# A change to a kernel

A Trainium2 kernel in raw Bass. Each change is traced through the code before it is run; then its result is given, and at the end why.

## The inputs

From the reference program:

~~~python
kernel_name = 'mk_vit_tower_d1_tok_img1024_r4_37fb39'
~~~

The reference program's inputs, by name, type and shape:

~~~text
x: float32 [64, 3, 96, 96]
L0_tok_ln1_g: float32 [768]
L0_tok_ln1_b: float32 [768]
L0_tok_W_proj: float32 [768, 256]
L0_tok_b_proj: float32 [256]
L0_tok_ln2_g: float32 [256]
L0_tok_ln2_b: float32 [256]
L0_tok_cls_token: float32 [1, 1, 256]
L0_tok_pos_emb: float32 [1, 37, 256]
L0_attn_Wd_q_w: float32 [256, 128]
L0_attn_Wd_q_b: float32 [128]
L0_attn_Wu_q_w: float32 [128, 256]
L0_attn_Wu_q_b: float32 [256]
L0_attn_Wq_r_w: float32 [128, 256]
L0_attn_Wq_r_b: float32 [256]
L0_attn_Wk_r_w: float32 [256, 256]
L0_attn_Wk_r_b: float32 [256]
L0_attn_Wd_kv_w: float32 [256, 128]
L0_attn_Wd_kv_b: float32 [128]
L0_attn_Wu_k_w: float32 [128, 256]
L0_attn_Wu_k_b: float32 [256]
L0_attn_Wu_v_w: float32 [128, 256]
L0_attn_Wu_v_b: float32 [256]
L0_attn_Wo_w: float32 [256, 256]
L0_attn_Wo_b: float32 [256]
L0_ffn_Wr: float32 [256, 8]
L0_ffn_br: float32 [8]
L0_ffn_Wi: float32 [8, 256, 1024]
L0_ffn_bi: float32 [8, 1024]
L0_ffn_Wg: float32 [8, 256, 1024]
L0_ffn_bg: float32 [8, 1024]
L0_ffn_Wo: float32 [8, 1024, 256]
L0_ffn_bo: float32 [8, 256]
L0_ffn_gamma: float32 [8, 256]
L0_ffn_beta: float32 [8, 256]
~~~

## The kernel

This version passes the check below. Parts that the changes do not touch are left out, as marked.

~~~python
import concourse.bass as bass
from concourse import mybir
from contextlib import ExitStack
IMAGES, PATCHES, TOKENS, DIM = 64, 36, 37, 256
PATCH_DIM = 768
ALL_TOKENS = IMAGES * TOKENS
PER_GROUP = 3
GROUPS = -(-IMAGES // PER_GROUP)
ROWS = PER_GROUP * TOKENS
HEADS, HEAD_DIM = 16, 16
LATENT = 128
EXPERTS, TOP, FFN = 8, 2, 1024
SLOT = 128
X_BUFFERS = 8
CODE = 5
SLOTS = (ALL_TOKENS * TOP + EXPERTS * (SLOT - 1)) // SLOT
CHUNKS = 8
CHUNK = ALL_TOKENS // CHUNKS
CHUNK_IMAGES = CHUNK // TOKENS
# ... lines 20 to 34 stand in the diff
        start += w
    return out, start
# ... lines 37 to 43 stand in the diff
    cols, const_width = constant_columns()
    whole = ExitStack()
    with whole:
        def sb(name, shape, dt=f32, ctx=whole):
            return ctx.enter_context(nc.sbuf_tensor(name, shape, dt))
        def pb(name, shape, ctx, dt=f32):
            return ctx.enter_context(nc.psum_tensor(name, shape, dt))
        def sem(name):
            return whole.enter_context(nc.semaphore(name))
        const = sb("const", [128, const_width])
        def cst(which, p=128):
# ... lines 55 to 61 stand in the diff
        early = ExitStack()
        def eb(name, shape, dt=f32):
            return sb(name, shape, dt, early)
        resid = eb("resid", [ROWS, GROUPS * DIM])
# ... lines 66 to 73 left out
        wr_sb = eb("wr_sb", [128, 2, EXPERTS])
# ... lines 75 to 77 left out
        ln2_g, ln2_b, cls_row, b_proj, b_v, b_o = (rowb[:, i * DIM:(i + 1) * DIM] for i in range(6))
        b_router = rowb[:, 6 * DIM:6 * DIM + EXPERTS]
# ... lines 80 to 87 stand in the diff
        wproj_sb = ob("wproj_sb", [128, 6, DIM])
        bias_raw = ob("bias_raw", [128, BIAS_COLS])
# ... lines 90 to 103 left out
        ln_ve = ob("ln_ve", [ROWS, 2, 3])
        ln_sd = ob("ln_sd", [ROWS, 2, 3])
# ... lines 106 to 112 stand in the diff
        rot = sb("rot", [128, 2, 3, CHUNK], f32, two)
        two.close()
# ... lines 115 to 125 left out
        inv_sum = tb("inv_sum", [ROWS, 2, HEADS])
        att = tb("att", [ROWS, 2, DIM])
# ... lines 128 to 148 stand in the diff
        def lb(name, shape, dt=f32):
            return sb(name, shape, dt, late)
# ... lines 151 to 153 left out
        wo_hl = [lb(f"wo_{p}", [128, 2 * WSZ], f32r) for p in ("hi", "lo")]
        bias_sb = lb("bias_sb", [2, 2 * WSZ], f32r)
# ... lines 156 to 162 stand in the diff
        hid = lb("hid", [128, 2, 512])
        hidT = [lb(f"hidT_{p}", [128, 2, 8, 128], f32r) for p in ("hi", "lo")]
        y_res = lb("y_res", [128, DIM])
        y_norm = lb("y_norm", [128, 2, DIM])
# ... lines 167 to 173 stand in the diff
        y_int = lb("y_int", [128, 2], i32)
# ... lines 175 to 189 stand in the diff
        def need(eng, name, n):
            if isinstance(n, int) and n <= 0:
                return
            eng.wait_ge(S[name], n)
        def need_first(eng, name, n):
            if isinstance(n, int) and n <= 0:
                return
            eng.wait_ge(S[name], n)
            eng.nop(nofuse=True)
# ... lines 199 to 207 left out
        def slot_groups(eng, group, tail):
            group(0, 0, 4)
            with eng.Fori(0, (SLOTS - 4 - tail) // X_BUFFERS) as turn:
                group(turn * X_BUFFERS + 4, 4, X_BUFFERS)
            if tail:
                group(SLOTS - tail, 4, tail)
        def live(g):
            return not isinstance(g, int) or 0 <= g < GROUPS
        def rows_of(g):
            return images_of(g) * TOKENS
# ... lines 218 to 225 left out
        def _(sp):
# ... lines 227 to 247 left out
            def out_high(q):
                need(sp, "piece_hi", q + 1)
                sp.dma_start(weight_hi[ds(q * 128, 128), :], hi_piece[:, :].bitcast(f32)).then_inc(S["hi_stored"], 16)
            def out_low(q):
                need(sp, "piece_lo", 2 * q + 2)
                sp.dma_start(weight_lo[ds(q * 128, 128), :], lo_piece[:, :].bitcast(f32)).then_inc(S["lo_stored"], 16)
            def piece_in(q):
                need(sp, "piece_lo", 2 * q)
                sp.dma_start(raw_piece[:, :], expert_weights[ds(q * 128, 128), :]).then_inc(S["piece_loaded"], 16)
            def within(pair, lo, hi):
                return not isinstance(pair, int) or lo <= pair < hi
            sp.wait_ge(S["bias_c"], 2)
            sp.dma_start(bias_parts.rearrange("t (p n) -> p t n", n=BIAS_COLS), bias_hl[:, :, :].bitcast(f32)).then_inc(S["bias_stored"], 16)
            def phase1(s, par, pair):
                if not (isinstance(s, int) and (s < 2 or s >= GROUPS)):
                    load_x(s, par)
                if par == 1:
                    if within(pair, 1, PIECES_EARLY + 1):
                        out_high(pair - 1)
                    if within(pair, 0, PIECES_EARLY):
                        piece_in(pair)
# ... lines 269 to 281 stand in the diff
                    q, late = PIECES_EARLY + pair, PIECES - PIECES_EARLY
                    if within(pair, 1, late + 1):
# ... lines 284 to 289 left out
                if live(g):
                    n = rows_of(g)
                    need(sp, "resid_done", g + 1)
                    sp.dma_start(out[ds(g * ROWS, n), :], resid[0:n, ds(g * DIM, DIM)]).then_inc(S["resid_stored"], 16)
            sweep(sp, body=phase3, **P3)
            sp.wait_ge(S["hi_stored"], 16 * PIECES)
# ... lines 296 to 301 stand in the diff
                need(sp, "up_loaded", UP_LOADS * e)
                need(sp, "down_loaded", DOWN_LOADS * e)
                need(sp, "rows5_loaded", 16 * e)
                if e >= 2:
                    if e == 2:
                        sp.wait_ge(S["plan_ready"], 1)
# ... lines 308 to 310 left out
                def load_part(j, name):
                    q = 3 * e + j
                    for dst, src in zip((wi_hl, wg_hl, wo_hl)[j], (weight_hi, weight_lo)):
                        sp.dma_start(dst[:, to].bitcast(f32), src[q * 128:(q + 1) * 128, :]).then_inc(S[name], 16)
                load_part(0, "up_loaded")
                load_part(1, "up_loaded")
                if e == 0:
                    sp.wait_ge(S["route_in"], 1)
# ... lines 319 to 323 left out
                if e >= 2:
                    sp.wait_ge(S["y_out_ready"], done + 1)
                sp.dma_start(exp_rows[:, (e % 2) * 2 * DIM:(e % 2 + 1) * 2 * DIM],
# ... lines 327 to 337 stand in the diff
            pool.tensor_tensor(bias_hl[:, 1, :], bias_raw[:, :], bias_hl[:, 0, :].bitcast(f32), ALU.subtract).then_inc(S["bias_c"], 1)
            def split_piece(pair, base, limit, half):
# ... lines 340 to 346 left out
                pool.tensor_tensor(lo_piece[:, part], raw_piece[:, part], hi_piece[:, part].bitcast(f32), ALU.subtract).then_inc(S["piece_lo"], 1)
            def phase1(s, par, pair):
                g = s - 3
                if live(g):
# ... lines 351 to 355 left out
                    pool.tensor_tensor(here, here, add_rows[0:n, :], ALU.add).then_inc(S["resid_c"], 1)
# ... lines 357 to 359 left out
            pool.wait_ge(S["rows_loaded"], 16 * (2 + PER_GROUP))
            pool.wait_ge(S["setup_c"], 4)
# ... lines 362 to 368 stand in the diff
                    need_first(pool, "scores_ps", 2 * (s - 1))
                    k_src = kT[:, 0, ds(s * ROWS, m * TOKENS)].rearrange("p (i t) -> p i t", t=TOKENS)
                    pool.tensor_tensor(
                        k_blocks[:, par, 0, 0:m * HEAD_SPAN].rearrange("p (i h t) -> p i h t", i=m, h=8),
                        k_src.unsqueeze(2).broadcast_to([128, m, 8, TOKENS]),
                        cst(C_HEAD).unsqueeze(1).unsqueeze(3).broadcast_to([128, m, 8, TOKENS]), ALU.mult).then_inc(S["keys_ready"], 1)
                    need_first(pool, "v_ps", s - 1)
                    pool.tensor_copy(lat_g[:, par, 0:m * TOKENS], latT[:, ds(s * ROWS, m * TOKENS)]).then_inc(S["keys_ready"], 1)
                if par == 1:
# ... lines 378 to 395 stand in the diff
                need_first(pool, "y_scaled_c", 2 * j + 1)
# ... lines 397 to 412 stand in the diff
            A = act.activation
            def phase1(s, par, pair):
# ... lines 415 to 425 left out
                A(ln_sd[:, par, :], ln_ve[:, par, :], ACT.Sqrt).then_inc(S["std_ready"], 1)
                g = s - 5
                if live(g):
                    n = rows_of(g)
                    need(act, "x1T_ps", g + 1)
                    A(x1T[:, :, ds(g * ROWS, n)], bank[4][:, 0:2 * ROWS].rearrange("p (k n) -> p k n", k=2)[:, :, 0:n],
                      ACT.Copy).then_inc(S["x1T_ready"], 1)
# ... lines 433 to 449 left out
            def phase3(s, par, pair):
# ... lines 451 to 471 left out
                if live(s):
                    m = images_of(s)
                    need(act, "scores_ps", 2 * (s - 1))
                    A(q_pad[:, par, :, :].rearrange("p h (i w) -> p h i w", i=PER_GROUP)[:, :, 0:m, 0:TOKENS],
                      qT[:, :, ds(s * ROWS, m * TOKENS)].rearrange("p h (i t) -> p h i t", t=TOKENS), ACT.Copy).then_inc(S["queries_ready"], 1)
                    k_src = kT[:, 1, ds(s * ROWS, m * TOKENS)].rearrange("p (i t) -> p i t", t=TOKENS)
                    blocks = k_blocks[:, par, 1, 0:m * HEAD_SPAN].rearrange("p (i h t) -> p i h t", i=m, h=8)
                    for h in range(8):
                        ins = A(blocks[:, :, h, :], k_src, ACT.Copy, scale=cst(C_HEAD)[:, h:h + 1])
                    ins.then_inc(S["keys_act_ready"], 1)
# ... lines 482 to 501 stand in the diff
                A(xsT[0][:, par, :, :], bank[7][:, 0:256].rearrange("p (k n) -> p k n", k=2), ACT.Copy).then_inc(S["xs_hi"], 1)
            def gated(j, c):
                need(act, "ug_ps", 2 * j + c + 2)
                need(act, "hid_ready", 2 * (j - 1) + c + 1)
                A(act_u[:, c, :], bank[2 * c][:, :], ACT.Gelu).then_inc(S["gelu_c"], 1)
                A(act_g[:, c, :], bank[2 * c + 1][:, :], ACT.Tanh, scale=0.5).then_inc(S["gelu_c"], 1)
            def split_hidden(j, par, c):
                need(act, "hidT_ps", 2 * j + c + 1)
                need(act, "y_ps", j)
                A(hidT[0][:, par, 4 * c:4 * c + 4, :], bank[4 + c][:, :].rearrange("p (k n) -> p k n", k=4), ACT.Copy, scale=0.5).then_inc(S["hid_hi"], 1)
            def slot(j, buf, first, last):
# ... lines 513 to 515 left out
                    split_hidden(j - 1, 1 - par, 1)
                if not last:
# ... lines 518 to 531 stand in the diff
        @block.vector
        def _(v):
            v.memset(x_in[:, :, :], 0.0).then_inc(S["setup_done"], 1)
            v.memset(ln_mv[:, :, :, :], 1.0).then_inc(S["setup_c"], 1)
            v.wait_ge(S["const_loaded"], 16)
            v.wait_ge(S["rows_loaded"], 16 * (2 + PER_GROUP))
            is_patch, is_cls = cst(C_PATCH, ROWS)[:, 0:1], cst(C_PATCH, ROWS)[:, 1:2]
            v.tensor_scalar(mul_rows[:, :], ln2_g, is_patch, None, ALU.mult).then_inc(S["setup_c"], 1)
            v.scalar_tensor_tensor(tmp_rows[:, :], ln2_b, is_patch, pos_sb[:, :], ALU.mult, ALU.add).then_inc(S["setup_c"], 1)
            v.wait_ge(S["setup_c"], 3)
            v.scalar_tensor_tensor(add_rows[:, :], cls_row, is_cls, tmp_rows[:, :], ALU.mult, ALU.add).then_inc(S["setup_c"], 1)
            def round_piece(pair, base, limit):
# ... lines 544 to 548 left out
                v.tensor_copy(hi_piece[:, :], raw_piece[:, :]).then_inc(S["piece_hi"], 1)
# ... lines 550 to 616 left out
            v.wait_ge(S["weights_loaded"], 16 * 6)
            def phase2(c, par, pair):
                for j in range(4):
# ... lines 620 to 629 left out
                    v.scalar_tensor_tensor(im(t[0]), im(ps[0]), colb[:, bcol:bcol + 1], table[0], ALU.add, ALU.mult).then_inc(S["rope_c"], 1)
                    v.scalar_tensor_tensor(im(t[1]), im(ps[1]), colb[:, bcol + 2:bcol + 3], table[1], ALU.add, ALU.mult).then_inc(S["rope_c"], 1)
                    need(v, "rope_c", tri * 4 + 1)
                    v.scalar_tensor_tensor(t[2], ps[2], colb[:, bcol + 4:bcol + 5], t[0], ALU.add, ALU.add).then_inc(S["rope_c"], 1)
                    need(v, "rope_c", tri * 4 + 3)
                    v.tensor_tensor((qT if q else kT)[:, half, ds(c * CHUNK, CHUNK)], t[2], t[1], ALU.add).then_inc(S["rope_c"], 1)
# ... lines 636 to 642 stand in the diff
            def copy_round(g, gp, r):
                n = rows_of(g)
# ... lines 645 to 701 left out
            def step(ins):
                count[0] += 1
                ins.then_inc(S["route_c"], 1)
                v.wait_ge(S["route_c"], count[0])
# ... lines 706 to 709 left out
            ins.then_inc(S["ln4_c"], 1)
            v.wait_ge(S["ln4_c"], GROUPS + 1)
            v.tensor_scalar(sc4[:, 0, :], mv4[:, :, 1], 1e-5, None, ALU.add).then_inc(S["ln4_c"], 1)
            v.wait_ge(S["sd4_ready"], 1)
            step(v.reciprocal(sc4[:, 2, :], sc4[:, 1, :]))
            step(v.tensor_tensor(sc4[:, 3, :], sc4[:, 2, :], sc4[:, 2, :], ALU.mult))
            step(v.tensor_tensor(sc4[:, 4, :], sc4[:, 3, :], sc4[:, 0, :], ALU.mult))
            step(v.tensor_scalar(sc4[:, 5, :], sc4[:, 4, :], -0.5, 1.5, ALU.mult, ALU.add))
# ... lines 718 to 732 stand in the diff
                                 bank[2][0:ROWS, 0:full].rearrange("p (g e) -> p g e", e=EXPERTS),
# ... lines 734 to 736 left out
            v.tensor_tensor(L(1), L(0), per_token(sm[0]), ALU.subtract).then_inc(S["route_in"], 1)
            v.wait_ge(S["exp4_ready"], 1)
# ... lines 739 to 742 left out
            def pick(src, best, sel, a, b):
# ... lines 744 to 747 left out
                step(v.tensor_tensor(sel, L(b), per_token(sm[3]), ALU.is_equal))
# ... lines 749 to 799 stand in the diff
                v.wait_ge(S["code_c"], i + 1)
                ahead = CODE - 2 - i
                lo, hi = max(0, -ahead), SLOTS - max(0, ahead)
                if i == 0:
                    v.tensor_copy(code[:, 0, lo:hi], smap_sum[:, lo + ahead:hi + ahead]).then_inc(S["code_c"], 1)
                else:
                    v.scalar_tensor_tensor(code[:, i, lo:hi], code[:, i - 1, lo:hi], float(EXPERTS), smap_sum[:, lo + ahead:hi + ahead],
                                           ALU.mult, ALU.add).then_inc(S["code_c"], 1)
# ... lines 808 to 814 stand in the diff
            v.memset(hid[0:2, 0, 0:128], 1.0).then_inc(S["ones_ready"], 1)
# ... lines 816 to 823 left out
            def gate(j, c):
                need(v, "gelu_c", 4 * j + 2 * c + 2)
                need(v, "hidT_ps", 2 * (j - 1) + c + 1)
                v.scalar_tensor_tensor(hid[:, c, :], act_g[:, c, :], 1.0, act_u[:, c, :], ALU.add, ALU.mult).then_inc(S["hid_ready"], 1)
# ... lines 828 to 876 left out
            def group(j, buf, count):
# ... lines 878 to 887 left out
        def _(pe):
            mm, tr = pe.matmul, pe.transpose
# ... lines 890 to 944 left out
            def phase3(s, par, pair):
# ... lines 946 to 990 left out
                if live(gb):
                    n, gp = rows_of(gb), 1 - par
                    need(pe, "v_ready", gb)
                    mm(bank[4][0:n, 0:DIM], lat_g[:, gp, 0:n], wvo_sb[:, 0, :], start=True, stop=True).then_inc(S["v_ps"], 1)
# ... lines 995 to 1008 left out
                    values_round(3)
# ... lines 1010 to 1036 stand in the diff
                need(pe, f"xs_loaded{buf}", (j - buf) * (16 // X_BUFFERS) + 16)
                need(pe, "xs_lo", j)
# ... lines 1039 to 1041 left out
            def up(j, par, c, e, w0):
# ... lines 1043 to 1046 left out
                for t, w in enumerate((wi_hl, wg_hl)):
                    dst = bank[2 * c + t][:, :]
                    mm(dst, ones2[:, :], bias_sb[:, ds(w0 + t * FFN + c * 512, 512)], start=True, stop=False)
                    for k in range(2):
                        at = ds(w0 + k * FFN + c * 512, 512)
# ... lines 1052 to 1061 left out
            def down(j, par, e):
# ... lines 1063 to 1067 left out
                for k in range(8):
                    at = ds(w0 + k * DIM, DIM)
# ... lines 1070 to 1088 left out
            def group(j, buf, count):
# ... lines 1090 to 1100 left out
def kernel(**inputs):
# ... lines 1102 to 1108 left out
    cols, width = constant_columns()
    consts = np.zeros((128, width), np.float32)
    p = np.arange(128)[:, None]
    def put(which, a):
        lo, hi = cols[which]
        consts[:, lo:hi] = np.broadcast_to(a, (128, hi - lo))
# ... lines 1115 to 1120 left out
    put(C_RANK, np.tile(EXPERTS - np.arange(EXPERTS), GROUPS)[None])
    put(C_VALID, p + ROWS * np.arange(GROUPS)[None] < ALL_TOKENS)
# ... lines 1123 to 1130 stand in the diff
    sign = np.tile(np.array([-1.0, 1.0], np.float32), half)[:, None]
    rope = np.stack([np.repeat(np.cos(angle).T, 2, axis=0), np.repeat(np.sin(angle).T, 2, axis=0) * sign]).astype(np.float32)
# ... lines 1133 to 1161 left out
    arrays = {k: np.ascontiguousarray(t) for k, t in arrays.items()}
    f32 = mybir.dt.float32
# ... lines 1164 to 1170 stand in the diff
    build(nc, **args)
    r = run(nc, [arrays], core_ids=[0])
    return r.results[0]["out"][:ALL_TOKENS].reshape(IMAGES, TOKENS, DIM)
~~~

## The check

Each version is built for the chip and then run in the instruction-level simulator with its race detector on. The run must end, and the outputs must be finite and agree with the reference within bounds. A version can fail by a data race, a semaphore race, a deadlock, NaN or inf, wrong values, a read of memory that it has not written, or a refusal by the build. The simulator fills memory that was never written with NaN and refuses most reads of bytes that still belong to an earlier tile. The race detector takes semaphore waits and drains, with what follows from them, as order. Queue order serves between TensorE's matmuls and transposes, except in the row-tile case below; on another engine it does not order a compute instruction's write after an earlier compute instruction's read, whatever the distance. It also counts as data races, when nothing orders them, two engines on one PSUM bank and 32-partition quadrant, reads included; two matmuls from different row tiles of one tiling mode into one bank and quadrant; and two Pool instructions in which different Q7 cores both read or both write the same 16 partitions, the cores being counted from each operand's start partition. A wait on an engine's compute instruction covers its earlier compute instructions. Most reads of SBUF or PSUM bytes last written under another tensor's name are refused, padding included.

## Change 1, to the kernel above

~~~diff
--- before.py
+++ after.py
@@ -20,15 +20,13 @@
 SCORE_SCALE = float(1.0 / (HEADS + 2 * LATENT) ** 0.5)
 HEAD_SPAN = TOKENS * (HEADS // 2)
 ROUND = 4
-ROW_TOKEN, ROW_WEIGHT = DIM, DIM + 1
-ROW = DIM + 1 + EXPERTS
 PIECE = 2 * FFN
 PIECES = 3 * EXPERTS
 PIECES_EARLY = 12
 BIAS_COLS = EXPERTS * (2 * FFN + DIM) // 128
-C_IDENT, C_BEFORE, C_ONES, C_HEAD, C_IMAGE, C_PATCH, C_RANK, C_VALID, C_THRESH, C_SLOTNO, C_NOT_IMAGE, C_TOKEN, C_PAD = range(13)
+C_IDENT, C_BEFORE, C_ONES, C_HEAD, C_IMAGE, C_PATCH, C_RANK, C_VALID, C_THRESH, C_SLOTNO, C_NOT_IMAGE, C_TOKEN, C_PAD, C_ROW = range(14)
 def constant_columns():
-    widths = [128, ROWS, ROWS, 8, 3, 2, GROUPS * 8, GROUPS, 8 * 19, SLOTS * 8, 3, GROUPS, 1]
+    widths = [128, ROWS, ROWS, 8, 3, 2, GROUPS * 8, GROUPS, 8 * 19, SLOTS * 8, 3, GROUPS, 1, 128]
     start, out = 0, []
     for w in widths:
         out.append((start, start + w))
@@ -37,7 +35,7 @@
 def images_of(g):
     return IMAGES - PER_GROUP * (GROUPS - 1) if isinstance(g, int) and g == GROUPS - 1 else PER_GROUP
 def build(nc, patches, consts, w_proj, rows_pack, pos, wd, wq, wk, wv_o, cols_pack, rope, w_router,
-          expert_weights, expert_bias, expert_rows, out, slots_in, bias_parts, weight_hi, weight_lo):
+          expert_weights, expert_bias, expert_rows, out, x2_rows, bias_parts, weight_hi, weight_lo):
     f32, f32r, i32 = mybir.dt.float32, mybir.dt.float32r, mybir.dt.int32
     ALU, ACT, AX = mybir.AluOpType, mybir.ActivationFunctionType, mybir.AxisListType
     ds = bass.ds
@@ -55,7 +53,8 @@
             a, b = cols[which]
             return const[0:p, a:b]
         ident = cst(C_IDENT)
-        choice_row = sb("choice_row", [ROWS, TOP, GROUPS], i32)
+        slot_token = sb("slot_token", [128, SLOTS], i32)
+        slot_weight = sb("slot_weight", [128, SLOTS])
         slot_expert = sb("slot_expert", [1, SLOTS], i32)
         tiles_done = sb("tiles_done", [1, EXPERTS], i32)
         slot_code = sb("slot_code", [1, SLOTS], i32)
@@ -80,8 +79,10 @@
         pos_sb = eb("pos_sb", [ROWS, DIM])
         ln4_stats = eb("ln4_stats", [ROWS, GROUPS, 6])
         raw_piece = eb("raw_piece", [128, PIECE])
-        hi_piece = eb("hi_piece", [128, PIECE], f32r)
-        lo_piece = eb("lo_piece", [128, PIECE], f32r)
+        no_rows = eb("no_rows", [128, DIM])
+        splitting = ExitStack()
+        hi_piece = sb("hi_piece", [128, PIECE], f32r, splitting)
+        lo_piece = sb("lo_piece", [128, PIECE], f32r, splitting)
         one = ExitStack()
         def ob(name, shape, dt=f32):
             return sb(name, shape, dt, one)
@@ -106,7 +107,6 @@
         ln_r0 = ob("ln_r0", [ROWS, 2, 3])
         ln_t = ob("ln_t", [ROWS, 2, 3, 3])
         ln_rs = ob("ln_rs", [ROWS, 2, 3])
-        fill = ob("fill", [128, 4, ROW])
         one.close()
         two = ExitStack()
         ctq = sb("ctq", [128, 2, CHUNK], f32, two)
@@ -128,21 +128,32 @@
         attT = tb("attT", [128, 2, 2, ROWS])
         att_b = tb("att_b", [ROWS, 2, DIM])
         three.close()
+        splitting.close()
         four = ExitStack()
         def fb(name, shape, dt=f32):
             return sb(name, shape, dt, four)
-        x2 = fb("x2", [ROWS, GROUPS, ROW])
-        x2T = fb("x2T", [128, 2, 2, ROWS])
+        CHOICES = TOP * GROUPS
+        PER_TURN = CHOICES // 4
+        fb("kept_free", [128, 1024])
+        at_row = fb("at_row", [ROWS, 2, PER_TURN, 128])
+        in_slot = fb("in_slot", [ROWS, CHOICES, SLOTS])
+        x2T = fb("x2T", [128, 2, 4 * ROWS])
+        x2 = fb("x2", [ROWS, GROUPS, DIM])
         mv4 = fb("mv4", [ROWS, GROUPS, 2])
         sc4 = fb("sc4", [ROWS, 8, GROUPS])
         NE = GROUPS * EXPERTS
         lg = fb("lg", [ROWS, 16, NE])
-        small = fb("small", [ROWS, 12, GROUPS])
-        cnt = fb("cnt", [ROWS, 8, EXPERTS])
+        RUN_PAD = 16 * EXPERTS
+        running = fb("running", [ROWS, 2, RUN_PAD + NE])
+        small = fb("small", [ROWS, 9, TOP, GROUPS])
+        row_int = fb("row_int", [ROWS, 2, TOP, GROUPS], i32)
+        cnt = fb("cnt", [ROWS, 5, 4 + EXPERTS])
         over = fb("over", [ROWS, EXPERTS * 19])
         smap = fb("smap", [1, SLOTS * 8])
         smap_sum = fb("smap_sum", [1, SLOTS])
         code = fb("code", [1, CODE, SLOTS])
+        slot_values = fb("slot_values", [ROWS, CHOICES, 2, SLOTS])
+        empty = fb("empty", [128, 2, SLOTS])
         four.close()
         early.close()
         late = ExitStack()
@@ -156,7 +167,7 @@
         ones2 = lb("ones2", [2, 128], f32r)
         bias_out = lb("bias_out", [2, 2 * DIM], f32r)
         exp_rows = lb("exp_rows", [128, 2 * 2 * DIM])
-        xs = lb("xs", [128, X_BUFFERS, ROW])
+        xs = lb("xs", [128, X_BUFFERS, DIM])
         xsT = [lb(f"xsT_{p}", [128, 2, 2, 128], f32r) for p in ("hi", "lo")]
         act_u = lb("act_u", [128, 2, 512])
         act_g = lb("act_g", [128, 2, 512])
@@ -167,7 +178,7 @@
         y_scaled = lb("y_scaled", [128, DIM])
         y_shifted = lb("y_shifted", [128, DIM])
         y_out = lb("y_out", [128, 2, DIM])
-        y_token = lb("y_token", [128, 2, 1], i32)
+        x_token = lb("x_token", [128, X_BUFFERS, 1], i32)
         y_st = lb("y_st", [128, 6])
         y_mv = lb("y_mv", [128, 2])
         y_sc = lb("y_sc", [128, 12])
@@ -175,15 +186,15 @@
         late.close()
         bank = [pb(f"bank{i}", [128, 512], whole) for i in range(8)]
         S = {n: sem(n) for n in (
-            "const_loaded wproj_loaded rows_loaded weights_loaded piece_loaded piece_hi piece_lo hi_stored lo_stored fill_ready x_loaded0 x_loaded1 setup_done setup_c "
+            "const_loaded wproj_loaded rows_loaded weights_loaded piece_loaded piece_hi piece_lo hi_stored lo_stored zeroed x_loaded0 x_loaded1 setup_done setup_c "
             "ln1_c ln2_c ln3_c ln_c std_ready x_norm_ready xT_ps x_affT_ready z_ps z_norm_ready resid_c "
             "x1_ready x1T_ps x1T_ready "
             "lat_ps lat_ready rope_ps rope_c "
             "attn_zero keys_ready keys_act_ready queries_ready scores_ps v_ps v_ready max_c p_wide_ready "
             "pT_ps pT_act pT_dve pv_ps att_c attT_ps attT_ready proj_ps resid_done "
-            "ln4_c x2_ready x2T_ps x2T_ready logits_ps sd4_ready route_c route_ps route_in exp4_ready "
-            "bias_loaded bias_c bias_stored filled resid_stored "
-            "scattered plan_ready code_c "
+            "ln4_c x2_ready x2T_ps x2T_ready logits_ps sd4_ready route_c totals_ps earlier_ps route_in exp4_ready "
+            "bias_loaded bias_c bias_stored pad_stored resid_stored "
+            "x2_stored rank_c in_slot_c weights_in tokens_in at_row_c slots_ps slot_table_c plan_ready code_c token_c "
             "up_loaded down_loaded rows5_loaded ones_ready added "
             "" + " ".join(f"xs_loaded{i}" for i in range(X_BUFFERS)) + " xsT_ps xs_hi xs_lo ug_ps gelu_c hid_ready hidT_ps hid_hi hid_lo y_ps y_c y_norm_ready y_scaled_c y_out_ready ").split()}
         block = whole.enter_context(nc.Block())
@@ -269,13 +280,9 @@
                 elif within(pair, 2, PIECES_EARLY + 2):
                     out_low(pair - 2)
             sweep(sp, body=phase1, **P1)
-            sp.wait_ge(S["fill_ready"], 2)
-            per = 128 * 4
-            for i in range(SLOTS // 4):
-                sp.dma_start(slots_in[i * per:(i + 1) * per, :].rearrange("(s p) d -> p s d", p=128),
-                             fill[:, :, :]).then_inc(S["filled"], 16)
-            sp.dma_start(out[ALL_TOKENS:ALL_TOKENS + 128, :], fill[:, 0, 0:DIM]).then_inc(S["filled"], 16)
-            sp.wait_ge(S["filled"], 16 * (SLOTS // 4 + 1))
+            sp.wait_ge(S["zeroed"], 1)
+            sp.dma_start(out[ALL_TOKENS:ALL_TOKENS + 128, :], no_rows[:, :]).then_inc(S["pad_stored"], 16)
+            sp.dma_start(x2_rows[ALL_TOKENS:ALL_TOKENS + 128, :], no_rows[:, :]).then_inc(S["pad_stored"], 16)
             sp.wait_ge(S["bias_stored"], 16)
             def phase3(s, par, pair):
                 if par == 0:
@@ -296,6 +303,10 @@
             sp.wait_ge(S["lo_stored"], 16 * PIECES)
             sp.wait_ge(S["resid_stored"], 16 * GROUPS)
             sp.wait_ge(S["x2_ready"], GROUPS)
+            full, rest = ROWS * (GROUPS - 1), rows_of(GROUPS - 1)
+            sp.dma_start(x2_rows[0:full, :].rearrange("(g p) d -> p g d", p=ROWS), x2[:, 0:GROUPS - 1, :]).then_inc(S["x2_stored"], 16)
+            sp.dma_start(x2_rows[full:full + rest, :], x2[0:rest, GROUPS - 1, :]).then_inc(S["x2_stored"], 16)
+            sp.wait_ge(S["pad_stored"], 32)
             bias_up = bias_parts[:, 0:2 * EXPERTS * FFN].rearrange("t (w e n) -> t w e n", w=2, e=EXPERTS)
             bias_down = bias_parts[:, 2 * EXPERTS * FFN:].rearrange("t (e n) -> t e n", e=EXPERTS)
             for e in range(EXPERTS):
@@ -327,11 +338,7 @@
                              expert_rows[e, :].partition_broadcast(128)).then_inc(S["rows5_loaded"], 16)
         @block.gpsimd
         def _(pool):
-            pool.memset(fill[:, :, :], 0.0).then_inc(S["fill_ready"], 1)
-            pool.wait_ge(S["fill_ready"], 1)
-            pool.wait_ge(S["const_loaded"], 16)
-            pool.tensor_copy(fill[:, :, ROW_TOKEN:ROW_TOKEN + 1].bitcast(i32),
-                             cst(C_PAD).unsqueeze(1).broadcast_to([128, 4, 1])).then_inc(S["fill_ready"], 1)
+            pool.memset(no_rows[:, :], 0.0).then_inc(S["zeroed"], 1)
             pool.wait_ge(S["bias_loaded"], 16)
             pool.tensor_copy(bias_hl[:, 0, :], bias_raw[:, :]).then_inc(S["bias_c"], 1)
             pool.wait_ge(S["bias_c"], 1)
@@ -362,7 +369,6 @@
             sweep(pool, body=phase1, **P1)
             pool.wait_ge(S["rope_c"], 4 * 4 * CHUNKS)
             pool.wait_ge(S["lat_ready"], 2 * CHUNKS)
-            pool.wait_ge(S["filled"], 16 * (SLOTS // 4 + 1))
             def phase3(s, par, pair):
                 if live(s):
                     m = images_of(s)
@@ -378,18 +384,26 @@
                     for half in range(2):
                         split_piece(pair, PIECES_EARLY, PIECES, half)
             sweep(pool, body=phase3, **P3)
+            pool.wait_ge(S["in_slot_c"], 1)
+            pool.tensor_tensor(slot_values[:, :, 1, :], in_slot[:, :, :], small[:, 6, :, :].rearrange("p c g -> p (c g)").unsqueeze(2).broadcast_to(
+                [ROWS, CHOICES, SLOTS]), ALU.mult).then_inc(S["weights_in"], 1)
             pool.wait_ge(S["plan_ready"], 1)
-            for g in range(GROUPS):
-                n = rows_of(g)
-                for c in range(TOP):
-                    pool.indirect_dma_start(out=slots_in, out_offset=bass.IndirectOffsetOnAxis(ap=choice_row[0:n, c, g:g + 1], axis=0),
-                                            in_=x2[0:n, g, :], in_offset=None).then_inc(S["scattered"], 16)
+            pool.wait_ge(S["x2_stored"], 32)
+            pool.wait_ge(S["pad_stored"], 32)
             pool.wait_ge(S["resid_stored"], 16 * GROUPS)
             pool.sem_inc(S["y_out_ready"], 1)
+            def gather(j, buf):
+                pool.tensor_copy(x_token[:, buf, :], slot_token[:, ds(j, 1)]).then_inc(S["token_c"], 1)
+                need_first(pool, "token_c", j + 1)
+                pool.indirect_dma_start(out=xs[:, buf, :], out_offset=None, in_=x2_rows,
+                                        in_offset=bass.IndirectOffsetOnAxis(ap=x_token[:, buf, :], axis=0)).then_inc(S[f"xs_loaded{buf}"], 16)
             def add_slot(j, buf):
                 par = buf % 2
                 e = pool.value_load(slot_expert[0:1, ds(j, 1)], min_val=0, max_val=EXPERTS - 1)
                 row = (e % 2) * (2 * DIM)
+                if not (isinstance(j, int) and j + 4 >= SLOTS):
+                    need_first(pool, "added", 16 * (j - 3))
+                    gather(j + 4, (buf + 4) % X_BUFFERS)
                 need_first(pool, "rows5_loaded", e * 16 + 16)
                 need_first(pool, "y_norm_ready", j + 1)
                 pool.tensor_tensor(y_scaled[:, :], y_norm[:, par, :], exp_rows[:, ds(row, DIM)], ALU.mult).then_inc(S["y_scaled_c"], 1)
@@ -397,16 +411,17 @@
                 pool.tensor_tensor(y_shifted[:, :], y_scaled[:, :], exp_rows[:, ds(row + DIM, DIM)], ALU.add).then_inc(S["y_scaled_c"], 1)
                 need_first(pool, "y_scaled_c", 2 * j + 2)
                 need_first(pool, "added", 16 * j)
-                pool.tensor_copy(y_token[:, par, :], xs[:, buf, ROW_TOKEN:ROW_TOKEN + 1].bitcast(i32))
-                pool.tensor_tensor(y_out[:, par, :], y_shifted[:, :], xs[:, buf, ds(e + ROW_WEIGHT, 1)].broadcast_to([128, DIM]),
+                pool.tensor_tensor(y_out[:, par, :], y_shifted[:, :], slot_weight[:, ds(j, 1)].broadcast_to([128, DIM]),
                                    ALU.mult).then_inc(S["y_out_ready"], 1)
                 need_first(pool, "y_out_ready", j + 2)
-                pool.indirect_dma_start(out=out, out_offset=bass.IndirectOffsetOnAxis(ap=y_token[:, par, :], axis=0),
+                pool.indirect_dma_start(out=out, out_offset=bass.IndirectOffsetOnAxis(ap=x_token[:, buf, :], axis=0),
                                         in_=y_out[:, par, :], in_offset=None, compute_op=ALU.add).then_inc(S["added"], 16)
             def group(j, buf, count):
                 for k in range(count):
                     add_slot(j + k, (buf + k) % X_BUFFERS)
-            slot_groups(pool, group, tail=0)
+            for j in range(4):
+                gather(j, j)
+            slot_groups(pool, group, tail=8)
             pool.wait_ge(S["added"], 16 * SLOTS)
         @block.scalar
         def _(act):
@@ -482,20 +497,22 @@
             sweep(act, body=phase3, **P3)
             act.wait_ge(S["ln4_c"], GROUPS + 2)
             A(sc4[:, 1, :], sc4[:, 0, :], ACT.Sqrt).then_inc(S["sd4_ready"], 1)
-            for g in range(GROUPS):
-                n = rows_of(g)
-                need(act, "x2T_ps", g + 1)
-                need(act, "logits_ps", g - 1)
-                A(x2T[:, g % 2, :, 0:n], bank[g % 2][:, 0:2 * ROWS].rearrange("p (k n) -> p k n", k=2)[:, :, 0:n], ACT.Copy).then_inc(S["x2T_ready"], 1)
+            for pair in range(GROUPS // 2):
+                need(act, "x2T_ps", pair + 1)
+                need(act, "logits_ps", pair - 1)
+                n = rows_of(2 * pair + 1)
+                width = 2 * ROWS + n if n < ROWS else 4 * ROWS
+                ins = A(x2T[:, pair % 2, 0:width], bank[pair % 2][:, 0:width], ACT.Copy)
+                if n < ROWS:
+                    ins = A(x2T[:, pair % 2, 3 * ROWS:3 * ROWS + n], bank[pair % 2][:, 3 * ROWS:3 * ROWS + n], ACT.Copy)
+                ins.then_inc(S["x2T_ready"], 1)
             act.wait_ge(S["route_in"], 1)
             A(lg[:, 2, :], lg[:, 1, :], ACT.Exp).then_inc(S["exp4_ready"], 1)
-            act.wait_ge(S["scattered"], 16 * 2 * GROUPS)
+            act.wait_ge(S["x2_stored"], 32)
             act.wait_ge(S["hi_stored"], 16 * PIECES)
             act.wait_ge(S["lo_stored"], 16 * PIECES)
             act.wait_ge(S["resid_stored"], 16 * GROUPS)
             act.wait_ge(S["plan_ready"], 1)
-            def load_slot(j, buf):
-                act.dma_start(xs[:, buf, :], slots_in[ds(j * SLOT, SLOT), :]).then_inc(S[f"xs_loaded{buf}"], 16)
             def split_x(j, par):
                 need(act, "xsT_ps", j + 1)
                 need(act, "ug_ps", 2 * (j - 1) + 1)
@@ -518,14 +535,9 @@
                     split_x(j + 1, 1 - par)
                 gated(j, 1)
                 split_hidden(j, par, 0)
-                if not (isinstance(j, int) and j + 4 >= SLOTS):
-                    need(act, "y_out_ready", j - 2)
-                    load_slot(j + 4, (buf + 4) % X_BUFFERS)
             def group(j, buf, count):
                 for k in range(count):
                     slot(j + k, (buf + k) % X_BUFFERS, isinstance(j, int) and j + k == 0, isinstance(j, int) and j + k + 1 == SLOTS)
-            for j in range(4):
-                load_slot(j, j)
             split_x(0, 0)
             slot_groups(act, group, tail=8)
             split_hidden(SLOTS - 1, (SLOTS - 1) % 2, 1)
@@ -636,7 +648,6 @@
             sweep(v, body=phase2, **P2)
             v.wait_ge(S["rope_c"], 4 * 4 * CHUNKS)
             v.wait_ge(S["rope_ps"], 4 * CHUNKS)
-            v.wait_ge(S["filled"], 16 * (SLOTS // 4 + 1))
             v.memset(q_pad[:, :, :, :], 0.0).then_inc(S["attn_zero"], 1)
             v.memset(v_one[:, :, :, :], 1.0).then_inc(S["attn_zero"], 1)
             v.wait_ge(S["attn_zero"], 2)
@@ -718,15 +729,20 @@
             step(v.tensor_tensor(sc4[:, 6, :], sc4[:, 2, :], sc4[:, 5, :], ALU.mult))
             for g in range(GROUPS):
                 n = rows_of(g)
-                v.tensor_scalar(x2[0:n, g, 0:DIM], resid[0:n, g * DIM:(g + 1) * DIM], mv4[0:n, g, 0:1], sc4[0:n, 6, g:g + 1],
+                v.tensor_scalar(x2[0:n, g, :], resid[0:n, g * DIM:(g + 1) * DIM], mv4[0:n, g, 0:1], sc4[0:n, 6, g:g + 1],
                                 ALU.subtract, ALU.mult).then_inc(S["x2_ready"], 1)
             def L(i, n=ROWS):
                 return lg[0:n, i, :].rearrange("p (g e) -> p g e", e=EXPERTS)
             def per_token(x):
                 return x.unsqueeze(2).broadcast_to([ROWS, GROUPS, EXPERTS])
-            sm = [small[:, i, :] for i in range(12)]
+            sm = [small[:, 0, 0, :], small[:, 0, 1, :], small[:, 1, 0, :], small[:, 1, 1, :], small[:, 2, 0, :], small[:, 2, 1, :],
+                  small[:, 3, 0, :], small[:, 3, 1, :]]
+            choice_weight, valid_weight, choice_pos, choice_slot, choice_at = (small[:, i, :, :] for i in (5, 6, 4, 7, 8))
+            v.memset(running[:, :, 0:RUN_PAD], 0.0).then_inc(S["rank_c"], 1)
+            v.memset(cnt[:, :, 0:4], 0.0).then_inc(S["rank_c"], 1)
+            v.wait_ge(S["rank_c"], 2)
             step(v.memset(lg[:, 0, :], 0.0))
-            v.wait_ge(S["logits_ps"], GROUPS)
+            v.wait_ge(S["logits_ps"], GROUPS // 2)
             full = (GROUPS - 1) * EXPERTS
             rest = rows_of(GROUPS - 1)
             step(v.tensor_tensor(lg[:, 0, 0:full].rearrange("p (g e) -> p g e", e=EXPERTS),
@@ -749,51 +765,71 @@
             pick(L(3), sm[4], L(6), 4, 5)
             step(v.scalar_tensor_tensor(L(7), L(6), -2.0, L(3), ALU.mult, ALU.add))
             pick(L(7), sm[5], L(8), 4, 5)
+            step(v.tensor_tensor(L(9), L(6), L(8), ALU.add))
+            v.tensor_tensor(L(10), L(9), per_token(cst(C_VALID, ROWS)), ALU.mult).then_inc(S["route_in"], 1)
             step(v.tensor_tensor(sm[6], sm[4], sm[5], ALU.add))
             step(v.reciprocal(sm[7], sm[6]))
-            step(v.tensor_tensor(sm[10], sm[4], sm[7], ALU.mult))
-            step(v.tensor_tensor(sm[11], sm[5], sm[7], ALU.mult))
-            step(v.tensor_tensor(L(9), L(6), L(8), ALU.add))
-            v.tensor_tensor(L(10), L(9), per_token(cst(C_VALID, ROWS)), ALU.mult).then_inc(S["route_in"], 1)
-            step(v.tensor_tensor(L(4), L(6), per_token(sm[10]), ALU.mult))
-            step(v.tensor_tensor(L(5), L(8), per_token(sm[11]), ALU.mult))
-            step(v.tensor_tensor(x2[:, :, ROW_WEIGHT:ROW], L(4), L(5), ALU.add))
-            step(v.tensor_copy(x2[:, :, ROW_TOKEN:ROW_TOKEN + 1].bitcast(i32), cst(C_TOKEN, ROWS).unsqueeze(2)))
-            v.wait_ge(S["route_ps"], 1)
-            NEh = NE
-            step(v.tensor_copy(lg[:, 11, :], bank[3][0:ROWS, 0:NEh]))
-            step(v.tensor_copy(lg[:, 12, :], bank[4][0:ROWS, 0:NEh]))
-            src, dst, shift = 12, 13, 1
+            v.tensor_tensor(choice_weight[:, 0, :], sm[4], sm[7], ALU.mult)
+            step(v.tensor_tensor(choice_weight[:, 1, :], sm[5], sm[7], ALU.mult))
+            step(v.tensor_tensor(valid_weight, choice_weight, cst(C_VALID, ROWS).unsqueeze(1).broadcast_to([ROWS, TOP, GROUPS]), ALU.mult))
+            v.wait_ge(S["totals_ps"], 1)
+            step(v.tensor_copy(running[:, 0, RUN_PAD:], bank[4][0:ROWS, 0:NE]))
+            src, shift = 0, 1
             while shift < GROUPS:
-                w = shift * EXPERTS
-                step(v.tensor_copy(lg[:, dst, 0:w], lg[:, src, 0:w]))
-                step(v.tensor_tensor(lg[:, dst, w:], lg[:, src, w:], lg[:, src, 0:NE - w], ALU.add))
-                src, dst, shift = dst, src, shift * 2
-            step(v.tensor_tensor(lg[:, 14, EXPERTS:], lg[:, 11, EXPERTS:], lg[:, src, 0:NE - EXPERTS], ALU.add))
-            step(v.tensor_copy(lg[:, 14, 0:EXPERTS], lg[:, 11, 0:EXPERTS]))
-            total = lg[:, src, NE - EXPERTS:NE]
+                w = RUN_PAD - shift * EXPERTS
+                step(v.tensor_tensor(running[:, 1 - src, RUN_PAD:], running[:, src, RUN_PAD:], running[:, src, w:w + NE], ALU.add))
+                src, shift = 1 - src, shift * 2
+            v.wait_ge(S["earlier_ps"], 1)
+            w = RUN_PAD - EXPERTS
+            step(v.tensor_tensor(lg[:, 14, :], bank[3][0:ROWS, 0:NE], running[:, src, w:w + NE], ALU.add))
+            total = running[:, src, RUN_PAD + NE - EXPERTS:]
             over_v = over[:, :].rearrange("p (e t) -> p e t", e=EXPERTS)
             step(v.tensor_tensor(over_v, total.unsqueeze(2).broadcast_to([ROWS, EXPERTS, 19]),
                                  cst(C_THRESH, ROWS).rearrange("p (e t) -> p e t", e=EXPERTS), ALU.is_gt))
-            step(v.tensor_reduce(cnt[:, 0, :], over_v, AX.X, ALU.add))
-            a, b = 0, 1
+            step(v.tensor_reduce(cnt[:, 0, 4:], over_v, AX.X, ALU.add))
+            a = 0
             for shift in (1, 2, 4):
-                step(v.tensor_copy(cnt[:, b, 0:shift], cnt[:, a, 0:shift]))
-                step(v.tensor_tensor(cnt[:, b, shift:], cnt[:, a, shift:], cnt[:, a, 0:EXPERTS - shift], ALU.add))
-                a, b = b, b + 1
-            step(v.memset(cnt[:, 6, :], 0.0))
-            step(v.tensor_scalar(cnt[:, 6, 1:], cnt[:, a, 0:EXPERTS - 1], float(SLOT), None, ALU.mult))
-            step(v.tensor_tensor(L(15), L(14), cnt[:, 6, :].unsqueeze(1).broadcast_to([ROWS, GROUPS, EXPERTS]), ALU.add))
-            for c, sel in enumerate((6, 8)):
-                step(v.tensor_tensor(L(4), L(15), L(sel), ALU.mult))
-                step(v.tensor_reduce(sm[8 + c], L(4), AX.X, ALU.add))
-                step(v.tensor_copy(choice_row[:, c, :], sm[8 + c]))
+                step(v.tensor_tensor(cnt[:, a + 1, 4:], cnt[:, a, 4:], cnt[:, a, 4 - shift:4 - shift + EXPERTS], ALU.add))
+                a += 1
+            tiles = cnt[:, a, 4:]
+            step(v.tensor_scalar(cnt[:, 4, 4:], cnt[:, a, 3:3 + EXPERTS], float(SLOT), None, ALU.mult))
+            step(v.tensor_tensor(L(15), L(14), cnt[:, 4, 4:].unsqueeze(1).broadcast_to([ROWS, GROUPS, EXPERTS]), ALU.add))
+            v.tensor_tensor(L(4), L(15), L(6), ALU.mult)
+            step(v.tensor_tensor(L(5), L(15), L(8), ALU.mult))
+            v.tensor_reduce(choice_pos[:, 0, :], L(4), AX.X, ALU.add)
+            step(v.tensor_reduce(choice_pos[:, 1, :], L(5), AX.X, ALU.add))
+            step(v.tensor_copy(row_int[:, 0, :, :], choice_pos))
+            step(v.tensor_scalar(row_int[:, 1, :, :], row_int[:, 0, :, :], 7, None, ALU.logical_shift_right))
+            step(v.tensor_copy(choice_slot, row_int[:, 1, :, :]))
+            flat = "p c g -> p (c g)"
+            v.scalar_tensor_tensor(choice_at, choice_slot, -float(SLOT), choice_pos, ALU.mult, ALU.add).then_inc(S["rank_c"], 1)
+            v.wait_ge(S["rank_c"], 3)
+            v.wait_ge(S["hi_stored"], 16 * PIECES)
+            v.wait_ge(S["lo_stored"], 16 * PIECES)
+            v.tensor_tensor(in_slot[:, :, :], cst(C_SLOTNO, ROWS).rearrange("p (j e) -> p e j", e=8)[:, 0:1, :].broadcast_to([ROWS, CHOICES, SLOTS]),
+                            choice_slot.rearrange(flat).unsqueeze(2).broadcast_to([ROWS, CHOICES, SLOTS]), ALU.is_equal).then_inc(S["in_slot_c"], 1)
+            v.wait_ge(S["in_slot_c"], 1)
+            v.tensor_tensor(slot_values[:, :, 0, :].rearrange("p (c g) j -> p c g j", c=TOP), in_slot[:, :, :].rearrange("p (c g) j -> p c g j", c=TOP),
+                            cst(C_TOKEN, ROWS).unsqueeze(1).unsqueeze(3).broadcast_to([ROWS, TOP, GROUPS, SLOTS]), ALU.mult).then_inc(S["tokens_in"], 1)
+            for turn in range(4):
+                need(v, "slots_ps", turn - 1)
+                v.tensor_tensor(at_row[:, turn % 2, :, :], cst(C_ROW, ROWS).unsqueeze(1).broadcast_to([ROWS, PER_TURN, 128]),
+                                choice_at.rearrange(flat)[:, turn * PER_TURN:(turn + 1) * PER_TURN].unsqueeze(2).broadcast_to([ROWS, PER_TURN, 128]),
+                                ALU.is_equal).then_inc(S["at_row_c"], 1)
             step(v.tensor_tensor(smap[0:1, :].rearrange("p (j e) -> p j e", e=8),
                                  cst(C_SLOTNO, 1).rearrange("p (j e) -> p j e", e=8),
-                                 cnt[0:1, a, :].unsqueeze(1).broadcast_to([1, SLOTS, 8]), ALU.is_ge))
+                                 tiles[0:1, :].unsqueeze(1).broadcast_to([1, SLOTS, 8]), ALU.is_ge))
             step(v.tensor_reduce(smap_sum[0:1, :], smap[0:1, :].rearrange("p (j e) -> p j e", e=8)[:, :, 0:7], AX.X, ALU.add))
             step(v.tensor_copy(slot_expert[0:1, :], smap_sum[0:1, :]))
-            step(v.tensor_copy(tiles_done[0:1, :], cnt[0:1, a, :]))
+            step(v.tensor_copy(tiles_done[0:1, :], tiles[0:1, :]))
+            v.wait_ge(S["slots_ps"], 4)
+            v.tensor_copy(slot_weight[:, :], bank[5][:, SLOTS:2 * SLOTS]).then_inc(S["slot_table_c"], 1)
+            v.tensor_scalar(empty[:, 0, :], bank[5][:, 0:SLOTS], 0.0, cst(C_PAD), ALU.is_equal, ALU.mult).then_inc(S["slot_table_c"], 1)
+            v.wait_ge(S["slot_table_c"], 2)
+            v.scalar_tensor_tensor(empty[:, 1, :], bank[5][:, 0:SLOTS], -1.0, empty[:, 0, :], ALU.add, ALU.add).then_inc(S["slot_table_c"], 1)
+            v.wait_ge(S["slot_table_c"], 3)
+            v.tensor_copy(slot_token[:, :], empty[:, 1, :]).then_inc(S["slot_table_c"], 1)
+            v.wait_ge(S["slot_table_c"], 4)
             v.engine_nop().then_inc(S["plan_ready"], 1)
             v.memset(code[:, :, :], 0.0).then_inc(S["code_c"], 1)
             for i in range(CODE):
@@ -808,7 +844,8 @@
             v.tensor_scalar(code[:, CODE - 1, 0:1], code[:, CODE - 2, 0:1], float(EXPERTS), None, ALU.mult).then_inc(S["code_c"], 1)
             v.wait_ge(S["code_c"], CODE + 2)
             v.tensor_copy(slot_code[:, :], code[:, CODE - 1, :]).then_inc(S["code_c"], 1)
-            v.wait_ge(S["scattered"], 16 * 2 * GROUPS)
+            v.wait_ge(S["x2_stored"], 32)
+            v.wait_ge(S["code_c"], CODE + 3)
             v.wait_ge(S["hi_stored"], 16 * PIECES)
             v.wait_ge(S["lo_stored"], 16 * PIECES)
             v.wait_ge(S["resid_stored"], 16 * GROUPS)
@@ -1010,27 +1047,42 @@
             sweep(pe, body=phase3, **P3)
             pe.wait_ge(S["att_c"], GROUPS)
             pe.wait_ge(S["resid_done"], GROUPS)
-            for g in range(GROUPS + 1):
-                if g < GROUPS:
-                    n = rows_of(g)
-                    need(pe, "x2_ready", g + 1)
-                    need(pe, "x2T_ready", g - 1)
-                    for k in range(2):
-                        ins = tr(bank[g % 2][:, k * ROWS:k * ROWS + n], x2[0:n, g, k * 128:(k + 1) * 128], ident[0:n, 0:n])
+            PAIRS = GROUPS // 2
+            for pair in range(PAIRS + 1):
+                if pair < PAIRS:
+                    need(pe, "x2_ready", 2 * pair + 2)
+                    need(pe, "x2T_ready", pair - 1)
+                    for i in range(2):
+                        g = 2 * pair + i
+                        n = rows_of(g)
+                        for k in range(2):
+                            at = (2 * i + k) * ROWS
+                            ins = tr(bank[pair % 2][:, at:at + n], x2[0:n, g, k * 128:(k + 1) * 128], ident[0:n, 0:n])
                     ins.then_inc(S["x2T_ps"], 1)
-                if g >= 1:
-                    h = g - 1
-                    n = rows_of(h)
-                    need(pe, "x2T_ready", h + 1)
-                    for k in range(2):
-                        ins = mm(bank[2][0:n, h * EXPERTS:(h + 1) * EXPERTS], x2T[:, h % 2, k, 0:n], wr_sb[:, k, :], start=(k == 0), stop=(k == 1))
+                if pair >= 1:
+                    need(pe, "x2T_ready", pair)
+                    for i in range(2):
+                        g = 2 * (pair - 1) + i
+                        n = rows_of(g)
+                        for k in range(2):
+                            at = (2 * i + k) * ROWS
+                            ins = mm(bank[2][0:n, g * EXPERTS:(g + 1) * EXPERTS], x2T[:, (pair - 1) % 2, at:at + n], wr_sb[:, k, :],
+                                     start=(k == 0), stop=(k == 1))
                     ins.then_inc(S["logits_ps"], 1)
             pe.wait_ge(S["route_in"], 2)
-            mm(bank[3][0:ROWS, 0:NE], cst(C_BEFORE, ROWS), lg[:, 10, :], start=True, stop=True)
-            mm(bank[4][0:ROWS, 0:NE], cst(C_ONES, ROWS), lg[:, 10, :], start=True, stop=True).then_inc(S["route_ps"], 1)
+            mm(bank[4][0:ROWS, 0:NE], cst(C_ONES, ROWS), lg[:, 10, :], start=True, stop=True).then_inc(S["totals_ps"], 1)
+            mm(bank[3][0:ROWS, 0:NE], cst(C_BEFORE, ROWS), lg[:, 10, :], start=True, stop=True).then_inc(S["earlier_ps"], 1)
+            pe.wait_ge(S["tokens_in"], 1)
+            pe.wait_ge(S["weights_in"], 1)
+            for turn in range(4):
+                pe.wait_ge(S["at_row_c"], turn + 1)
+                for i in range(PER_TURN):
+                    choice = turn * PER_TURN + i
+                    ins = mm(bank[5][:, 0:2 * SLOTS], at_row[:, turn % 2, i, :], slot_values[:, choice, :, :].rearrange("p t j -> p (t j)"),
+                             start=(choice == 0), stop=(choice == CHOICES - 1))
+                ins.then_inc(S["slots_ps"], 1)
             pe.sem_inc(S["ug_ps"], 1)
             pe.sem_inc(S["y_ps"], 1)
-            pe.wait_ge(S["plan_ready"], 1)
             pe.wait_ge(S["ones_ready"], 2)
             pe.wait_ge(S["code_c"], CODE + 3)
             def turn_x(j, buf):
@@ -1123,8 +1175,10 @@
     put(C_THRESH, np.tile(SLOT * np.arange(19), EXPERTS)[None])
     put(C_SLOTNO, np.repeat(np.arange(SLOTS), 8)[None])
     put(C_NOT_IMAGE, np.where(p // TOKENS == np.arange(3)[None], 0.0, -1e30))
-    put(C_TOKEN, p + ROWS * np.arange(GROUPS)[None])
-    put(C_PAD, p + ALL_TOKENS)
+    number = p + ROWS * np.arange(GROUPS)[None]
+    put(C_TOKEN, np.where(number < ALL_TOKENS, number + 1, 0))
+    put(C_PAD, p + ALL_TOKENS + 1)
+    put(C_ROW, np.arange(128)[None])
     half = DIM // 2
     theta = (np.float32(10000.0) ** (np.float32(-2.0) * np.arange(half, dtype=np.float32))).astype(np.float32) / np.float32(half)
     angle = (np.arange(TOKENS, dtype=np.float32)[:, None] * theta[None, :].astype(np.float32)).astype(np.float32)
@@ -1164,7 +1218,7 @@
     nc = bacc.Bacc("TRN2", target_bir_lowering=False, num_devices=1)
     args = {k: nc.dram_tensor(k, t.shape, f32, kind="ExternalInput").ap() for k, t in arrays.items()}
     args["out"] = nc.dram_tensor("out", (ALL_TOKENS + 128, DIM), f32, kind="ExternalOutput").ap()
-    args["slots_in"] = nc.dram_tensor("slots_in", (SLOTS * SLOT, ROW), f32, kind="Internal").ap()
+    args["x2_rows"] = nc.dram_tensor("x2_rows", (ALL_TOKENS + 128, DIM), f32, kind="Internal").ap()
     for part in ("weight_hi", "weight_lo"):
         args[part] = nc.dram_tensor(part, (PIECES * 128, PIECE), f32, kind="Internal").ap()
     args["bias_parts"] = nc.dram_tensor("bias_parts", (2, 128 * BIAS_COLS), f32, kind="Internal").ap()
~~~

### Trace

1. The hunks in order.
 - Constants: `C_ROW` (14 names, 14 widths). `slots_in` becomes `x2_rows`. `choice_row` becomes `slot_token` and `slot_weight`.
 - SBUF: `no_rows` joins `early`; `hi_piece` and `lo_piece` move to `splitting`, closed before `four`; `fill` goes. `four` gains `kept_free`, `at_row`, `in_slot`, `running`, `row_int`, `slot_values`, `empty`. `xs` narrows to DIM; `x_token` replaces `y_token`.
 - SP: two pad stores, two `x2_stored` stores.
 - Pool: new `zeroed` memset, a weights product, gathers, `tail=8`.
 - ACT: paired `x2T` copies, slot loads gone.
 - Vector: routing rewritten, slot table from bank 5.
 - TensorE: paired transposes and logits, `totals_ps`/`earlier_ps`, 44 matmuls into bank 5.

2. Sizes. SLOTS = (4736 + 1016)//128 = 44, GROUPS = 22, CHOICES = 44, PER_TURN = 11. Take E as the start of `four`, which is also where `hi_piece` began. `kept_free` is E..E+4096, `at_row` to E+15360, `in_slot` to E+23104, `x2T` to E+26656, `x2` to E+49184. The pieces occupy E..E+16384, so only `at_row` and `in_slot` meet them. Before either is written stand `v.wait_ge(S["hi_stored"], 16 * PIECES)` and the same for `lo_stored`. These close the piece stores, and the piece writers precede the stores.

3. Does the space fit? `four` totals 85,200 bytes. The start E depends on lines 66 to 73, left out, so the total cannot be formed. Dropping 16 KiB of pieces below `four` pays for much of the growth.

4. Removed Pool wait on `const_loaded`. The bias operations do not use constants. Before phase 1 Pool waits `setup_c` 4, and the vector engine raised the later counts only after `const_loaded`. Covered.

5. Removed `filled` waits on Pool and vector. They protected `fill`, which is gone. `no_rows` lies in `early`, so phases 1 to 3 do not reuse it; `late` does, and SP has `sp.wait_ge(S["pad_stored"], 32)` before its first weight load. `bias_hl` was read by a different DMA, which `filled` never counted.

6. Paired transposes. Pair 0: groups 0 and 1 at columns 0, 111, 222, 333 of bank 0, 444 columns used. Pair 2 reuses bank 0 after `x2T_ready` 1, the copy of pair 0. ACT's pair 2 overwrites `x2T[:,0]` after `logits_ps` 1, the logits of pair 0. Pair 10: groups 20 and 21, n = 37; the first copy covers 0:259, the second 333:370. Only written columns are read, and matmuls use exactly `at:at+n`. The increment on the second copy covers the first. Vector waits for 11 `logits_ps`.

7. Counts. `running` has a zero pad of 128 columns in both halves, memset under `rank_c` 2. Shifts 1, 2, 4, 8, 16 read from w = 120, 112, 96, 64, 0; 16 still fits. Five swaps end at src = 1, and w = 120 gives the exclusive sum. `cnt` has four zeros in front: shift 4 reads 0:8, the exclusive tile count reads 3:11. Rows 0 to 4 are all inside five.
 Bank 4 is read while TensorE may write bank 3: different banks. Bank 3 is read after `earlier_ps`.

8. Are the unstepped vector writes safe? `L(4)` precedes `step` of `L(5)`; `choice_pos[:,0]` precedes the step of `[:,1]`; `choice_weight[:,0]` likewise. Each following wait covers the earlier instruction. The index split writes int32, shifts by 7, then converts back; position p gives slot p>>7 and row p-128*slot. In raw-bit mode, the Trainium skill states, an immediate is a raw 32-bit pattern; the integer 7 is passed as an integer. How the builder encodes it is not printed, and no printed line tells against it.

9. Slot table. `at_row` is [111, 128] per choice, `slot_values` [111, 88], output 128 by 88 in one bank. `start` is set only on choice 0, no other group opens in bank 5 meanwhile. `at_row` turn 2 waits `slots_ps` 1, so turn 0's matmuls have finished. Pool and vector write different planes of `slot_values`; TensorE waits on both. Each table cell sums one nonzero term: token+1 or the weight. Invalid tokens have value 0 and weight 0. An empty cell gives 0 - 1 + p + 2369 = p + 2368, a pad row. A used cell gives its token. Pad rows run to 2495, inside the 2496 rows. Tokens are distinct within a slot, so the accumulate has unique rows.

10. Instruction forms. The token product has three free dimensions, as the printed `k_blocks` product has on Pool. Pool reads `in_slot` and `small`, both SBUF. Vector instructions on bank 5 take one PSUM tensor each; `empty` is SBUF.

11. Could the wait graph lock? Vector waits for the pieces, stored by SP in phase 3. Vector turn 2 waits for TensorE, which waits for `weights_in`; Pool needs only `in_slot_c`, raised earlier. `plan_ready` follows `slots_ps` 4. SP's early loads need `route_in`, and `x2_stored` needs nothing from Pool. No cycle appears.

12. Gathers. Pool waits `plan_ready`, `x2_stored` 32, `pad_stored` 32 and `resid_stored`. Bodies: 0..3, four turns covering 4..35, tail 36..43. At j = 4, gather 8 goes to buffer 0 after `added` 16, so slot 0's add has read `x_token[:,0]`, and slot 0's normalised result shows TensorE finished with `xs`. At j = 39 gather 43 goes to buffer 3. From 40 the guard stops it. `token_c` reaches j+1 before gather j. Adds are serial through `added` 16*j, so partial counts from two adds cannot mix. Per-buffer semaphores give (j-buf)*2+16: 16 for j = 0, 32 for j = 8, matching one gather each.

13. Late buffers over `four`. ACT waits `x2_stored` and `plan_ready` before splitting; vector waits `x2_stored` and `code_c` 8 before the `hid` memset; Pool has the waits of step 12. `plan_ready` implies `slots_ps` 4, so `at_row`, `in_slot` and `slot_values` are dead. loads experts 0 and 1 before `plan_ready`: with 32 KiB for each weight pair the last of these, `exp_rows`, lies near the start of `four`, presumably reaching no further than `kept_free`. Could it reach `at_row`? The offsets need lines 66 to 73 and 151 to 153, left out. No printed line shows an overlap.

14. TensorE lost `plan_ready`. It waits `code_c` CODE+3, whose increments follow it on the vector engine. Bank 5 is next used for `hidT`, after `hid_ready`, hence after vector's table reads.

15. Weighing. No fault follows from the printed lines. The riskiest new accesses are the `at_row` and `in_slot` writes over the former pieces, closed by the `hi_stored`/`lo_stored` waits, and the early expert loads beside `kept_free`, whose offsets are not printed. The forecast is a pass, with layout as the residual doubt.

Verdict before the run: it passes the check (chance of passing: 75 in 100).

### Result

The version passed the check.

## Why change 1 passed

A near version read memory that it had not written, or went out of bounds:

~~~text
RuntimeError: Attempt to read data for sbuf tensor lo_piece (id: 30) accessed memory that's potentially conflicting with
  - x2 (line 46, 
~~~

From that version to this one:

~~~diff
--- before.py
+++ after.py
@@ -133,4 +133,9 @@
         def fb(name, shape, dt=f32):
             return sb(name, shape, dt, four)
+        CHOICES = TOP * GROUPS
+        PER_TURN = CHOICES // 4
+        fb("kept_free", [128, 1024])
+        at_row = fb("at_row", [ROWS, 2, PER_TURN, 128])
+        in_slot = fb("in_slot", [ROWS, CHOICES, SLOTS])
         x2T = fb("x2T", [128, 2, 4 * ROWS])
         x2 = fb("x2", [ROWS, GROUPS, DIM])
@@ -138,5 +143,4 @@
         sc4 = fb("sc4", [ROWS, 8, GROUPS])
         NE = GROUPS * EXPERTS
-        CHOICES = TOP * GROUPS
         lg = fb("lg", [ROWS, 16, NE])
         RUN_PAD = 16 * EXPERTS
@@ -149,8 +153,5 @@
         smap_sum = fb("smap_sum", [1, SLOTS])
         code = fb("code", [1, CODE, SLOTS])
-        in_slot = fb("in_slot", [ROWS, CHOICES, SLOTS])
         slot_values = fb("slot_values", [ROWS, CHOICES, 2, SLOTS])
-        PER_TURN = CHOICES // 4
-        at_row = fb("at_row", [ROWS, 2, PER_TURN, 128])
         empty = fb("empty", [128, 2, SLOTS])
         four.close()
@@ -804,4 +805,6 @@
             v.scalar_tensor_tensor(choice_at, choice_slot, -float(SLOT), choice_pos, ALU.mult, ALU.add).then_inc(S["rank_c"], 1)
             v.wait_ge(S["rank_c"], 3)
+            v.wait_ge(S["hi_stored"], 16 * PIECES)
+            v.wait_ge(S["lo_stored"], 16 * PIECES)
             v.tensor_tensor(in_slot[:, :, :], cst(C_SLOTNO, ROWS).rearrange("p (j e) -> p e j", e=8)[:, 0:1, :].broadcast_to([ROWS, CHOICES, SLOTS]),
                             choice_slot.rearrange(flat).unsqueeze(2).broadcast_to([ROWS, CHOICES, SLOTS]), ALU.is_equal).then_inc(S["in_slot_c"], 1)
~~~

The pass depends on what lies on the old piece bytes. `hi_piece` holds E..E+8192 and `lo_piece` E+8192..E+16384, where E is the point at which `splitting.close()` returns the space to `four`.

In the near version `x2T` filled E..E+3552 and `x2` E+3552..E+26080, covering all of `lo_piece`. No printed vector wait on `lo_stored` stands before the `x2` writes. The message says a read of `lo_piece` met bytes potentially conflicting with `x2`. The reader is likely SP's `out_low` store into `weight_lo`; the message does not name it. The deciding rule comes from the message and the check: most reads of bytes last written under another tensor's name are refused.

This version puts `kept_free`, `at_row` and `in_slot` first, so `x2T` starts at E+23104 and `x2` at E+26656, past the pieces. The tensors of `four` now on piece bytes are `kept_free`, which no printed line writes, and `at_row` and `in_slot`. Both are written on the vector engine after `v.wait_ge(S["hi_stored"], 16 * PIECES)` and the same wait on `lo_stored`, so all 24 stores of each half have finished. On a chip, an early `x2` write could put wrong bytes into `weight_lo`; not run.

The trace in hindsight. The forecast was right. Step 2 decided it, with the offsets and both store waits. Its "only `at_row` and `in_slot` meet them" is false: `kept_free` lies on E..E+4096 too, unwritten. Step 3's "`four` totals 85,200 bytes" is false: the printed shapes add to 84,848. Step 11's "`x2_stored` needs nothing from Pool" is false: SP first waits for `lo_stored`, and `out_low` needs Pool's `piece_lo`; that Pool work precedes its `in_slot_c` wait, so no cycle follows. Step 11 is also too wide twice, without making a cycle: SP's `phase1` already stores the first 12 pieces, and expert 0's `load_part(0, "up_loaded")` and `load_part(1, "up_loaded")` stand before the `route_in` wait. The pass settles, for the build and the simulator, the open doubts on space (step 3), the shift immediate (step 8) and the early loads beside `kept_free` (step 13). Steps 3 and 13 rested on left-out lines, and step 13 on "presumably".

To carry over. To carry over: when an SBUF buffer's scope is closed early so that later tensors reuse its bytes, lay out the new tensors by offset and check that each one that a compute instruction writes there comes, by waits or drains or what follows from them, after every read and every write of the old buffer, by DMAs and by compute instructions.
